# A change to a kernel

A Trainium2 kernel in raw Bass. Each change is traced through the code before it is run; then its result is given, and at the end why.

## The inputs

From the reference program:

~~~python
kernel_name = 'mk_prb_d1_jaxref_r4_38bd3c'
_drawn_inputs = setup_inputs
def setup_inputs(seed: int=0):
    np.random.seed(seed)
    _w = jnp.asarray
    def _L0_attn_setup():
        import jax, jax.numpy as jnp
        import numpy as np
        K_FACTOR = 0.5
        key = jax.random.key(seed)
        k1, k2, k3, k4 = jax.random.split(key, 4)
        B, S, H, I = (1, 512, 1024, 2752)
        x = jax.random.normal(k1, (B, S, H), dtype=jnp.float32)
        w_gate = jax.random.normal(k2, (I, H), dtype=jnp.float32) * 0.02
        w_up = jax.random.normal(k3, (I, H), dtype=jnp.float32) * 0.02
        w_down = jax.random.normal(k4, (H, I), dtype=jnp.float32) * 0.02
        return {'x': x, 'w_gate': w_gate, 'w_up': w_up, 'w_down': w_down}
    _L0_attn_in = _L0_attn_setup()
    def _L0_ffn_setup():
        import jax, jax.numpy as jnp
        import numpy as np
        HID, INT, LAT, NE, K = (1024, 2048, 512, 8, 2)
        LN_EPS = 1e-05
        def _layernorm(x, gamma, beta):
            mu = jnp.mean(x, axis=-1, keepdims=True)
            var = jnp.var(x, axis=-1, keepdims=True)
            return (x - mu) * jax.lax.rsqrt(var + LN_EPS) * gamma + beta
        key = jax.random.key(seed)
        ks = jax.random.split(key, 8)
        s = lambda d: 1.0 / np.sqrt(d)
        return {'hidden_states': jax.random.normal(ks[0], (4, 512, HID), jnp.float32), 'gate_w': jax.random.normal(ks[1], (HID, NE), jnp.float32) * s(HID), 'up_w': jax.random.normal(ks[2], (HID, INT), jnp.float32) * s(HID), 'down_w': jax.random.normal(ks[3], (INT, HID), jnp.float32) * s(INT), 'fc1_w': jax.random.normal(ks[4], (HID, LAT), jnp.float32) * s(HID), 'fc2_w': jax.random.normal(ks[5], (LAT, HID), jnp.float32) * s(LAT), 'expert_w': jax.random.normal(ks[6], (LAT, LAT), jnp.float32), 'ln_gamma': jnp.ones((HID,), jnp.float32), 'ln_beta': jnp.zeros((HID,), jnp.float32)}
    _L0_ffn_in = _L0_ffn_setup()
    _d = {'L0_attn_x': _L0_attn_in['x'], 'L0_attn_w_gate': _L0_attn_in['w_gate'], 'L0_attn_w_up': _L0_attn_in['w_up'], 'L0_attn_w_down': _L0_attn_in['w_down'], 'L0_ffn_gate_w': _L0_ffn_in['gate_w'], 'L0_ffn_up_w': _L0_ffn_in['up_w'], 'L0_ffn_down_w': _L0_ffn_in['down_w'], 'L0_ffn_fc1_w': _L0_ffn_in['fc1_w'], 'L0_ffn_fc2_w': _L0_ffn_in['fc2_w'], 'L0_ffn_expert_w': _L0_ffn_in['expert_w'], 'L0_ffn_ln_gamma': _L0_ffn_in['ln_gamma'], 'L0_ffn_ln_beta': _L0_ffn_in['ln_beta']}
    _x0 = _d['L0_attn_x']
    _d['L0_attn_x'] = jax.random.normal(jax.random.fold_in(jax.random.key(seed), 1), (4, 512, 1024), dtype=_x0.dtype)
    del _x0
    return _d
def setup_inputs(seed=0):
    import zlib
    import numpy as np
    out = dict(_drawn_inputs(seed))
    spreads = {'L0_ffn_ln_gamma': (1.0, 0.2), 'L0_ffn_ln_beta': (0.0, 0.1)}
    factors = {}
    for name, (base, spread) in spreads.items():
        noise = np.random.default_rng([zlib.crc32(name.encode()), seed]).standard_normal(out[name].shape)
        drawn = base * np.exp(spread * noise) if base else spread * noise
        out[name] = jnp.asarray(drawn.astype(out[name].dtype))
    for name, factor in factors.items():
        out[name] = (out[name] * factor).astype(out[name].dtype)
    return out
~~~

## The kernel

This version passes the check below. Parts that the changes do not touch are left out, as marked.

~~~python
from contextlib import ExitStack
import numpy as np
import concourse.bass as bass
from concourse import mybir
F32 = mybir.dt.float32
F32R = mybir.dt.float32r
I32 = mybir.dt.int32
U8 = mybir.dt.uint8
BF16 = mybir.dt.bfloat16
I16 = mybir.dt.int16
ALU = mybir.AluOpType
ACT = mybir.ActivationFunctionType
AX = mybir.AxisListType
P = 128
N = 512
TOKENS, HID = 2048, 1024
GATED, SHARED, LATENT, EXPERTS = 2752, 2048, 512, 8
KEPT = GATED - GATED // 2
EPS = 1e-5
TILES = N // P
BLOCKS = TOKENS // N
HK = HID // P
LK = LATENT // P
GK = -(-GATED // P)
# ... lines 25 to 39 stand in the diff
for _s, (_name, _n) in enumerate(STEPS):
    START[_name], END[_name], SET[_name] = _m, _m + _n - 1, _s % 2
    _m += _n
GRANULES = _m
ENDS = sorted(END.values())
# ... lines 45 to 50 stand in the diff
    FILLED[key] = len(FILLED)
# ... lines 52 to 61 stand in the diff
for _t in range(TILES):
    _fill(("out", 0, _t), _t)
for _t in range(TILES):
    for _h in range(2):
        _fill(("token", _t, _h), 2 * (_t % 2) + _h)
# ... lines 67 to 74 stand in the diff
    bank, use = USE[key]
# ... lines 76 to 102 stand in the diff
            return ctx.enter_context(nc.sbuf_tensor(name, shape, dt))
        def over(name, shape, dt, offset):
            return nc.alloc_sbuf_tensor_at(name, shape, dt, offset=offset)
# ... lines 106 to 122 stand in the diff
        positive = sb("positive", [P, GK, TILES, P], U8)
        rows = sb("rows", [P, 2, HID], F32)
        relu2 = rows[:, :, :].rearrange("p a (b n) -> p (a b) n", n=N)
        gamma_all = sb("gamma_all", [P, HID], F32)
        beta_all = sb("beta_all", [P, HID], F32)
        ident = sb("ident", [P, P], F32)
        junk_v = sb("junk_v", [P, GK, P], U8)
        junk_s = sb("junk_s", [P, GK, P], BF16)
# ... lines 131 to 140 left out
        top = sb("top", [P, TILES, 8], F32)
# ... lines 142 to 147 left out
        banks = [ctx.enter_context(nc.psum_tensor(f"bank{i}", [P, N], F32)) for i in range(8)]
        raw_loaded = [sem(f"raw_loaded{i}") for i in range(RING)]
# ... lines 150 to 152 left out
        hi_ready = sem("hi_ready")
        lo_ready = sem("lo_ready")
        granule_used = sem("granule_used")
        bank_filled = sem("bank_filled")
        bank_emptied = [sem(f"bank_emptied{i}") for i in range(8)]
        operand_hi = sem("operand_hi")
        hidden_lo = sem("hidden_lo")
        silu_done = sem("silu_done")
        signs_done = sem("signs_done")
        mag_ready = sem("mag_ready")
        route_ready = sem("route_ready")
# ... lines 164 to 169 stand in the diff
        prod_ready = sem("prod_ready")
        norm_step = sem("norm_step")
        std_ready = sem("std_ready")
        apply_step = sem("apply_step")
        tokens_ready = sem("tokens_ready")
        stored = sem("stored")
        def source(m):
# ... lines 177 to 193 stand in the diff
            n = P if k < GK - 1 else LAST
            return w_down[k * P:k * P + n, i * N:(i + 1) * N], n, N
        def rows_of(t):
            return rows[:, t % 2, :]
        block = ctx.enter_context(nc.Block())
        @block.sync
# ... lines 200 to 218 stand in the diff
                    load_granule(m + RING)
                    for t in range(TILES):
                        if m == RESIDUAL_LOAD[t]:
                            if t < 2:
                                sp.wait_ge(hidden_lo, (b + 1) * SC * TILES + 1)
                            else:
                                sp.wait_ge(apply_step, b * 4 * TILES + 4 * (t - 1))
                            load_rows(b, t)
                        if m == TOKENS_LOAD[t]:
                            if t < 2:
                                sp.wait_ge(apply_step, b * 4 * TILES + 4 * (t + 3))
# ... lines 230 to 232 left out
                for t in range(TILES):
                    bank, value = emptied(b, ("out", 1, t))
# ... lines 235 to 240 left out
            sp.wait_ge(stored, 16 * (TILES * BLOCKS + 1))
        @block.gpsimd
        def _(pool):
            pool.memset(ident[:, :], 0.0).then_inc(ident_ready, 1)
# ... lines 245 to 274 stand in the diff
                act.activation(std[:, t:t + 1], var[:, t:t + 1], ACT.Sqrt).then_inc(std_ready, 1)
            def count(b, k, n, t):
# ... lines 277 to 281 left out
            def turn_tokens(t, fills):
                for h in range(2):
                    act.wait_ge(bank_filled, fills[h])
                    half = HK // 2
                    act.activation(tok[0][:, h * half:(h + 1) * half, t * P:(t + 1) * P],
                                   banks[2 * (t % 2) + h][:, :].rearrange("p (k n) -> p k n", n=P),
                                   ACT.Copy).then_inc(operand_hi, 1)
            def read_step(b, name):
                kind, i = name
# ... lines 291 to 297 stand in the diff
                        act.wait_ge(bank_filled, filled(b, (*name, t)))
                        if i < GC - 1:
                            act.activation(mag[:, 4 * i:4 * i + 4, t, :],
                                           banks[bank][:, :].rearrange("p (k n) -> p k n", n=P),
                                           ACT.Silu).then_inc(bank_emptied[bank], 1)
                        else:
# ... lines 304 to 313 stand in the diff
                        act.wait_ge(bank_filled, filled(b, (*name, t)))
                        act.activation(relu2[:, t, :], banks[bank][:, :], ACT.Relu).then_inc(bank_emptied[bank], 1)
                        act.wait_ge(bank_emptied[bank], emptied(b, (*name, t))[1])
                        act.activation(hidden[0][:, i % 2 * TILES + t, :], relu2[:, t, :],
                                       ACT.Square).then_inc(operand_hi, 1)
                    if kind == "routed":
                        act.wait_ge(bank_filled, filled(b, (*name, t)))
# ... lines 321 to 332 stand in the diff
                        if m - n in SEARCH_AT:
                            count(b, SEARCH_AT[m - n], n, t)
                    for t in range(TILES):
                        if m == NORM_AT[t]:
                            standard(TILES + 8 * b + t, t)
                        if m == TOKENS_AT[t]:
# ... lines 339 to 349 stand in the diff
                pe.matmul(out, left[0], right[0], start=first, stop=False)
                pe.matmul(out, left[0], right[1], start=False, stop=False)
                return pe.matmul(out, left[1], right[0], start=False, stop=last)
            def wait_bank(b, key):
                bank, value = emptied(b, key)
                pe.wait_ge(bank_emptied[bank], value - 1)
            def turn_token(t):
                for h in range(2):
                    for k in range(HK // 2):
                        last = pe.transpose(banks[2 * (t % 2) + h][:, k * P:(k + 1) * P],
# ... lines 360 to 370 stand in the diff
                m = START[name] + k
                _, n, width = source(m)
                r = m % RING
                pe.wait_ge(lo_ready, b * GRANULES + m + 1)
# ... lines 375 to 385 stand in the diff
                if kind == "out" and i == 0:
                    bank, value = emptied(b, ("turn", 0, k))
                    pe.wait_ge(bank_emptied[bank], value)
                right = [part[0:n, r, 0:width] for part in w]
                for t in range(TILES):
# ... lines 391 to 394 left out
                    if kind in ("gate", "up"):
                        last = product(out[:, 0:width], [p[:, k, s] for p in tok], right, k == 0, k == count - 1)
# ... lines 397 to 407 stand in the diff
                if k < count - 1:
                    last.then_inc(granule_used, 1)
            for s in bank_emptied:
# ... lines 411 to 429 stand in the diff
                            t = TURN_AFTER.index(k)
                            pe.wait_ge(tokens_ready, TILES * (b + 1) + t + 1)
# ... lines 432 to 435 left out
        def _(dve):
# ... lines 437 to 448 left out
            def normalise(e, t, loads):
                dve.wait_ge(rows_loaded[t % 2], 16 * loads)
                moments(e, t, rows_of(t))
                inverse(e, t)
                dve.tensor_scalar(rows_of(t), rows_of(t), mv[:, t, 0:1], rstd[:, t:t + 1], ALU.subtract,
                                  ALU.mult).then_inc(tokens_ready, 1)
            def turn_tokens(t, highs):
                for h in range(2):
                    half = HK // 2
                    bank = 2 * (t % 2) + h
                    s = slice(t * P, (t + 1) * P)
                    dve.wait_ge(operand_hi, highs + h + 1)
# ... lines 461 to 471 stand in the diff
                        bank, value = emptied(b, ("gate", c, t))
                        dve.wait_ge(bank_emptied[bank], value)
# ... lines 474 to 477 left out
                for i, (ks, ns) in enumerate(parts):
                    dve.tensor_scalar(positive[:, ks, :, ns], mag[:, ks, :, ns], 0.0, 2.0, ALU.is_ge,
                                      ALU.mult).then_inc(signs_done, 1)
                    dve.wait_ge(signs_done, b * (GC + 1) + c + i + 1)
                    bits = mag[:, ks, :, ns].bitcast(I32)
                    dve.tensor_scalar(bits, bits, 0x7FFFFFFF, None, ALU.bitwise_and).then_inc(mag_ready, 1)
# ... lines 484 to 493 stand in the diff
                if kind == "gate":
                    read_gate(b, i)
# ... lines 496 to 509 stand in the diff
                        over_bank, over_value = emptied(b, ("routed" if i < 2 else "shared", i % 2, t))
                        dve.wait_ge(bank_emptied[over_bank], over_value)
                        dve.tensor_tensor(acc[:, t, cols], banks[bank][:, :], acc[:, t, cols],
# ... lines 513 to 543 stand in the diff
                dve.wait_ge(search, at)
                dve.scalar_tensor_tensor(out=step[:, :], in0=cnt[:, :], scalar=float(PAD + 1), in1=cand[:, :],
                                         op0=ALU.is_le, op1=ALU.mult).then_inc(search, 1)
# ... lines 547 to 558 left out
            def drop_ties(b):
# ... lines 560 to 574 left out
                with dve.If(excess > 0):
# ... lines 576 to 591 left out
                    for t in range(TILES):
# ... lines 593 to 598 left out
                                                 op0=ALU.is_le, op1=ALU.mult)
                        dve.drain()
# ... lines 601 to 619 stand in the diff
                    dve.wait_ge(bank_filled, filled(b, ("out", i, t)))
# ... lines 621 to 623 left out
            def apply_norm(b, t):
                at = (b * TILES + t) * 4
# ... lines 626 to 633 left out
                dve.tensor_tensor(acc[:, t, :], acc[:, t, :], rows_of(t), ALU.add).then_inc(apply_step, 1)
            dve.sem_inc(norm_step, 1)
# ... lines 636 to 644 stand in the diff
                    if m in READ_AT:
                        read_step(b, READ_AT[m])
# ... lines 647 to 653 stand in the diff
                            settle(b, SEARCH_AT[m] - 1)
                        search_bit(b, SEARCH_AT[m])
# ... lines 656 to 663 stand in the diff
                                bank, value = emptied(b, ("shared", i, t))
                                dve.wait_ge(bank_emptied[bank], value)
# ... lines 666 to 669 left out
                        if m == TOKENS_AT[t]:
# ... lines 671 to 680 stand in the diff
                    if m == OUT1 + RING:
                        add_out(b, 0)
                add_out(b, 1)
def kernel(**inputs):
    import concourse.bacc as bacc
    from concourse.bass_utils import run_bass_kernel_spmd
# ... lines 687 to 702 stand in the diff
~~~

## The check

Each version is built for the chip and then run in the instruction-level simulator with its race detector on. The run must end, and the outputs must be finite and agree with the reference within bounds. A version can fail by a data race, a semaphore race, a deadlock, NaN or inf, wrong values, a read of memory that it has not written, or a refusal by the build. The simulator fills memory that was never written with NaN and refuses most reads of bytes that still belong to an earlier tile.

## Change 1, to the kernel above

~~~diff
--- before.py
+++ after.py
@@ -25,15 +25,15 @@
 LAST = GATED - (GK - 1) * P
 PAD = P - LAST
 GC = -(-GATED // N)
-GATE_TAIL = GATED - (GC - 1) * N
+TAIL = GATED - (GC - 1) * N
 SC = SHARED // N
 RING = 4
 BITS = 31
 STEPS = [(("gate", c), HK) for c in range(GC)]
-STEPS += [(("latent", 0), HK), (("hidden", 0), HK), (("expert", 0), LK), (("hidden", 1), HK),
+STEPS += [(("latent", 0), HK), (("hidden", 0), HK), (("hidden", 1), HK),
           (("routed", 0), LK), (("routed", 1), LK), (("shared", 0), HK), (("shared", 1), HK),
           (("hidden", 2), HK), (("hidden", 3), HK), (("shared", 2), HK), (("shared", 3), HK)]
-STEPS += [(("up", c), HK) for c in range(GC)]
+STEPS += [(("up", c), HK) for c in range(GC - 1)]
 STEPS += [(("out", 0), GK), (("out", 1), GK)]
 START, END, SET = {}, {}, {}
 _m = 0
@@ -45,6 +45,7 @@
 INNER = GRANULES - len(STEPS)
 TURN_AFTER = [5, 9, 13, 17]
 AHEAD = 4
+TURN_LEAD = 5
 FILLED, USE = {}, {}
 USES = [0] * 8
 def _fill(key, bank):
@@ -52,10 +53,11 @@
     USE[key] = (bank, USES[bank])
     USES[bank] += 1
 for _name, _n in STEPS[:-2]:
+    if _name == ("up", GC - 2):
+        for _c in range(AHEAD):
+            _fill(("turn", 0, _c), _c)
     for _t in range(TILES):
         _fill((*_name, _t), 4 * SET[_name] + _t)
-for _c in range(AHEAD):
-    _fill(("turn", 0, _c), 4 + _c % 4)
 for _k in range(GK):
     if _k + AHEAD < GK:
         _fill(("turn", 0, _k + AHEAD), 4 + (_k + AHEAD) % 4)
@@ -67,8 +69,13 @@
 for _t in range(TILES):
     _fill(("out", 1, _t), 4 + _t)
 FILLS = len(FILLED)
-FIRST_FILLS = 2 * TILES
-FIRST_USES = [2, 2, 2, 2, 0, 0, 0, 0]
+FIRST = [("token", 0), ("token", 1), ("weights", 0), ("token", 2), ("token", 3), ("weights", 1)]
+FIRST_AT, _m = {}, 0
+for _key in FIRST:
+    FIRST_AT[_key] = _m
+    _m += 2 if _key[0] == "token" else LK
+FIRST_FILLS = _m
+FIRST_USES = [2, 2, 2, 2, 2, 2, 2, 2]
 def filled(b, key):
     return FIRST_FILLS + b * FILLS + FILLED[key] + 1
 def emptied(b, key):
@@ -76,27 +83,52 @@
     return bank, 1 + FIRST_USES[bank] + b * USES[bank] + use + 1
 def released(b, m):
     return RING + b * INNER + sum(1 for x in range(m + 1) if x not in ENDS)
+UP0, OUT0, OUT1 = START[("up", 0)], START[("out", 0)], START[("out", 1)]
+HIGH_FROM = {"latent": 0, "hidden": LK, "turn": LK + SC * TILES, "token": LK + SC * TILES + GK}
+HIGHS = LK + SC * TILES + GK + 2 * TILES
+def highs(b, kind, n):
+    return 2 * TILES + b * HIGHS + HIGH_FROM[kind] + n
 READ_AT = {END[name] + RING: name for name, _ in STEPS if name[0] not in ("up", "out")}
-READ_UP_AT = {END[("up", c)] + (RING if c < GC - 1 else 1): ("up", c) for c in range(GC)}
-SEARCH_FROM = END[("gate", GC - 1)] + RING + 1
-UP0, OUT0, OUT1 = START[("up", 0)], START[("out", 0)], START[("out", 1)]
-SEARCH_AT = {SEARCH_FROM: 0}
+READ_UP_AT = {END[("up", c)] + (RING if c < GC - 2 else 1): ("up", c) for c in range(GC - 1)}
+SEARCH_AT = {END[("gate", GC - 1)] + RING + 1: 0}
 while len(SEARCH_AT) < BITS:
-    SEARCH_AT[max(SEARCH_AT) + (4 if max(SEARCH_AT) < UP0 else 3)] = len(SEARCH_AT)
-SEARCH_END = max(SEARCH_AT) + 3
-PRODUCT_AT = {max(SEARCH_END + 6 + g, END[("up", g)] + RING + 1): g for g in range(GC - 1)}
-PRODUCT_AT[OUT0 + 1] = GC - 1
+    _last = max(SEARCH_AT)
+    SEARCH_AT[_last + (3 if _last >= UP0 or len(SEARCH_AT) % 2 else 4)] = len(SEARCH_AT)
+SEARCH_FROM, SEARCH_END = min(SEARCH_AT), max(SEARCH_AT) + 3
+MASK_AT = {SEARCH_END + 1: 0, SEARCH_END + 2: 1, SEARCH_END + 3: 2, SEARCH_END + 4: GC - 1}
+MASK_AT[max(SEARCH_END + 5, END[("up", 3)] + RING + 1)] = 3
+MASK_AT[OUT0 + 2] = 4
+GATED_AT = {OUT0 - TURN_LEAD + c: c for c in range(GK)}
+TURNED_AT = {OUT0 - TURN_LEAD + 3 + c: c for c in range(AHEAD)}
+TURNED_AT.update({OUT0 + c: c for c in range(AHEAD, GK)})
+assert len(GATED_AT) == GK and len(MASK_AT) == GC
+SQUARE_AT = {END[("hidden", i)] + RING + 1 + t: (i, t) for i in range(SC) for t in range(TILES)}
+GPSIMD_HI = [m for m in range(SEARCH_FROM, OUT0) if m % 3 == 1]
 NORM_AT = [OUT0 + 2 + 3 * t for t in range(TILES)]
 TOKENS_AT = [OUT0 + 18, OUT0 + 20, OUT1 + 10, OUT1 + 14]
-RESIDUAL_LOAD = [UP0 + 8, UP0 + 9, NORM_AT[0] + 3, NORM_AT[1] + 3]
+RESIDUAL_LOAD = [UP0 + 10, UP0 + 11, NORM_AT[0] + 3, NORM_AT[1] + 3]
 TOKENS_LOAD = [OUT0 + 14, OUT0 + 15, OUT1 + 7, OUT1 + 11]
 VECTOR_TILES = (0, 1)
 SCALAR_TILES = tuple(t for t in range(TILES) if t not in VECTOR_TILES)
 NV, NS = len(VECTOR_TILES), len(SCALAR_TILES)
+def scalar_his(b, m):
+    return b * (GRANULES - len(GPSIMD_HI)) + sum(1 for x in range(m + 1) if x not in GPSIMD_HI)
+def ring_slot_free(eng, raw_loaded, granule_used, bank_filled, b, m):
+    eng.wait_ge(raw_loaded[m % RING], 16 * (b * (GRANULES // RING) + m // RING + 1))
+    before = m - RING
+    if before == -1:
+        eng.wait_ge(bank_filled, FIRST_FILLS + b * FILLS)
+    elif before < 0:
+        eng.wait_ge(granule_used, b * INNER + RING + before + 2)
+    elif before in ENDS:
+        name = next(s for s in END if END[s] == before)
+        eng.wait_ge(bank_filled, filled(b, (*name, TILES - 1)))
+    else:
+        eng.wait_ge(granule_used, released(b, before))
 def searched(k):
     return 1 + k * (3 + NV)
 SEARCHES = searched(BITS) + TILES + 4
-def program(nc, x, w_gate, w_up, w_down, up_w, down_w, fc1_w, expert_w, fc2_w, gamma, beta, y):
+def program(nc, x, w_gate, w_up, w_down, up_w, down_w, fc1_w, expert_w, fc2_w, gamma, beta, routed_w, y):
     ctx = ExitStack()
     with ctx:
         def sb(name, shape, dt):
@@ -106,17 +138,20 @@
         def sem(name):
             return ctx.enter_context(nc.semaphore(name))
         size = GK * TILES * P * 4
-        base = -(-nc.sbuf_base // 32) * 32
-        acc_at, a_at, u_at = base, base + TILES * HID * 4, base + TILES * HID * 4 + size
-        u_size = 4 * HK * N * 4 // 2 + 2 * LK * N * 4
-        sb("regions", [P, (TILES * HID * 4 + size + max(size, u_size)) // 4], F32)
+        acc_at = -(-nc.sbuf_base // 32) * 32
+        a_at = acc_at + TILES * HID * 4
+        u_at = a_at + size
+        sb("regions", [P, (TILES * HID * 4 + 2 * size) // 4], F32)
         acc = over("acc", [P, TILES, HID], F32, acc_at)
         latent = [over(f"latent{i}", [P, LK, N], F32R, acc_at + i * LK * N * 4) for i in range(2)]
         mag = over("mag", [P, GK, TILES, P], F32, a_at)
         prod = over("prod", [P, GK, TILES, P], F32, u_at)
         prod_t = [over("prod_t0", [P, GK, N], F32R, a_at), over("prod_t1", [P, GK, N], F32R, u_at)]
         hidden = [over(f"hidden{i}", [P, HK, N], F32R, u_at + i * HK * N * 4) for i in range(2)]
-        expert = [over(f"expert{i}", [P, LK, N], F32R, u_at + 2 * HK * N * 4 + i * LK * N * 4) for i in range(2)]
+        expert_raw = over("expert_raw", [P, LK, N], F32, a_at)
+        fc2_raw = over("fc2_raw", [P, LK, HID], F32, a_at + LK * N * 4)
+        expert = [over(f"expert{i}", [P, LK, N], F32R, a_at + (3 + i) * LK * N * 4) for i in range(2)]
+        fc2 = [over(f"fc2_{i}", [P, LK, HID], F32R, u_at + i * LK * HID * 4) for i in range(2)]
         tok = [sb(f"tok{i}", [P, HK, N], F32R) for i in range(2)]
         raw = sb("raw", [P, RING, N], F32)
         w = [sb(f"w{i}", [P, RING, N], F32R) for i in range(2)]
@@ -164,6 +199,12 @@
         search = sem("search")
         counted = sem("counted")
         squared = sem("squared")
+        gpsimd_hi = sem("gpsimd_hi")
+        first_loaded = sem("first_loaded")
+        first_hi = sem("first_hi")
+        first_lo = sem("first_lo")
+        first_sum = sem("first_sum")
+        routed_stored = sem("routed_stored")
         kept = sem("kept")
         masked = sem("masked")
         constants_set = sem("constants_set")
@@ -177,17 +218,15 @@
             name = max((s for s in START if START[s] <= m), key=lambda s: START[s])
             (kind, i), k = name, m - START[name]
             if kind in ("gate", "up"):
-                width = N if i < GC - 1 else GATE_TAIL + (EXPERTS if kind == "gate" else 0)
+                width = N if i < GC - 1 else TAIL + EXPERTS + TAIL
                 src = w_gate if kind == "gate" else w_up
                 return src[k * P:(k + 1) * P, i * N:i * N + width], P, width
             if kind == "latent":
                 return fc1_w[k * P:(k + 1) * P, :], P, N
-            if kind == "expert":
-                return expert_w[k * P:(k + 1) * P, :], P, N
             if kind == "hidden":
                 return up_w[k * P:(k + 1) * P, i * N:(i + 1) * N], P, N
             if kind == "routed":
-                return fc2_w[k * P:(k + 1) * P, i * N:(i + 1) * N], P, N
+                return routed_w[k * P:(k + 1) * P, i * N:(i + 1) * N], P, N
             if kind == "shared":
                 k += HK * (i // 2)
                 return down_w[k * P:(k + 1) * P, i % 2 * N:(i % 2 + 1) * N], P, N
@@ -200,19 +239,25 @@
         def _(sp):
             def load_granule(m):
                 src, n, width = source(m % GRANULES)
+                if m == START[("routed", 0)]:
+                    sp.wait_ge(routed_stored, 16)
                 sp.dma_start(raw[0:n, m % RING, 0:width], src).then_inc(raw_loaded[m % RING], 16)
             def load_rows(b, t):
                 sp.dma_start(rows_of(t), x[bass.ds(((b % BLOCKS) * TILES + t) * P, P), :])\
                   .then_inc(rows_loaded[t % 2], 16)
             for t in range(2):
                 load_rows(0, t)
+            sp.dma_start(expert_raw[:, :, :], expert_w.rearrange("(k p) n -> p k n", p=P)).then_inc(first_loaded, 16)
+            sp.dma_start(fc2_raw[:, :, :], fc2_w.rearrange("(k p) n -> p k n", p=P)).then_inc(first_loaded, 16)
             sp.dma_start(gamma_all[:, :], gamma.to_broadcast([P, HID])).then_inc(consts_loaded, 16)
             sp.dma_start(beta_all[:, :], beta.to_broadcast([P, HID])).then_inc(consts_loaded, 16)
             for m in range(RING):
                 load_granule(m)
             for t in range(2, TILES):
-                sp.wait_ge(bank_filled, 2 * (t - 2) + 2)
+                sp.wait_ge(bank_filled, FIRST_AT[("token", t - 2)] + 2)
                 load_rows(0, t)
+            sp.wait_ge(first_sum, 2 * LK)
+            sp.dma_start(routed_w.rearrange("(k p) n -> p k n", p=P), acc[:, :, :]).then_inc(routed_stored, 16)
             with sp.Fori(0, BLOCKS) as b:
                 for m in range(GRANULES):
                     sp.wait_ge(lo_ready, b * GRANULES + m + 1)
@@ -245,30 +290,44 @@
             pool.wait_ge(ident_ready, 1)
             pool.affine_select(out=ident[:, :], in_=ident[:, :], compare_op=ALU.not_equal, fill=1.0,
                                base=0, pattern=[[-1, P]], channel_multiplier=1).then_inc(ident_ready, 1)
+            for k in range(LK):
+                pool.wait_ge(first_hi, 2 * k + 1)
+                pool.tensor_tensor(expert[1][:, k, :], expert_raw[:, k, :], expert[0][:, k, :],
+                                   ALU.subtract).then_inc(first_lo, 1)
+                pool.wait_ge(first_hi, 2 * k + 2)
+                for h in range(2):
+                    s = slice(h * N, (h + 1) * N)
+                    pool.tensor_tensor(fc2[1][:, k, s], fc2_raw[:, k, s], fc2[0][:, k, s],
+                                       ALU.subtract).then_inc(first_lo, 1)
             with pool.Fori(0, BLOCKS) as b:
                 for m in range(GRANULES):
                     _, n, width = source(m)
                     r = m % RING
-                    pool.wait_ge(hi_ready, b * GRANULES + m + 1)
-                    pool.tensor_tensor(w[1][0:n, r, 0:width], raw[0:n, r, 0:width], w[0][0:n, r, 0:width],
-                                       ALU.subtract).then_inc(lo_ready, 1)
+                    words, hi, lo = (v[0:n, r, 0:width] for v in (raw, *w))
+                    if m in GPSIMD_HI:
+                        ring_slot_free(pool, raw_loaded, granule_used, bank_filled, b, m)
+                        pool.drain()
+                        pool.tensor_scalar(hi, words, 1.0, 1.0, ALU.mult, ALU.mult).then_inc(gpsimd_hi, 1)
+                        pool.wait_ge(gpsimd_hi, b * len(GPSIMD_HI) + GPSIMD_HI.index(m) + 1)
+                    else:
+                        pool.wait_ge(hi_ready, scalar_his(b, m))
+                    pool.tensor_tensor(lo, words, hi, ALU.subtract).then_inc(lo_ready, 1)
+                    if m in SQUARE_AT:
+                        i, t = SQUARE_AT[m]
+                        pool.wait_ge(operand_hi, highs(b, "hidden", i * TILES + t + 1))
+                        pool.tensor_tensor(relu2[:, t, :], relu2[:, t, :], relu2[:, t, :],
+                                           ALU.mult).then_inc(squared, 1)
+                    if m in GATED_AT:
+                        c = GATED_AT[m]
+                        pool.wait_ge(masked, (b * GC + c // 4 + 1) * TILES)
+                        pool.tensor_tensor(prod[:, c, :, :], prod[:, c, :, :], mag[:, c, :, :],
+                                           ALU.mult).then_inc(prod_ready, 1)
         @block.scalar
         def _(act):
             def split(b, m):
                 _, n, width = source(m)
                 r = m % RING
-                act.wait_ge(raw_loaded[r], 16 * (b * (GRANULES // RING) + m // RING + 1))
-                before = m - RING
-                if before < 0:
-                    if before == -1:
-                        act.wait_ge(bank_filled, FIRST_FILLS + b * FILLS)
-                    else:
-                        act.wait_ge(granule_used, b * INNER + RING + before + 2)
-                elif before in ENDS:
-                    name = next(s for s in END if END[s] == before)
-                    act.wait_ge(bank_filled, filled(b, (*name, TILES - 1)))
-                else:
-                    act.wait_ge(granule_used, released(b, before))
+                ring_slot_free(act, raw_loaded, granule_used, bank_filled, b, m)
                 act.activation(w[0][0:n, r, 0:width], raw[0:n, r, 0:width], ACT.Copy).then_inc(hi_ready, 1)
             def standard(e, t):
                 act.wait_ge(norm_step, 5 * e + 5)
@@ -291,7 +350,7 @@
                 if kind == "latent":
                     act.wait_ge(stored, 16 * (b * TILES + 1))
                 if kind == "routed" and i == 0:
-                    act.wait_ge(route_ready, b + 1)
+                    act.wait_ge(route_ready, (b + 1) * (TILES + 1))
                 for t in range(TILES):
                     bank = USE[(*name, t)][0]
                     if kind == "gate":
@@ -304,10 +363,9 @@
                             act.activation(mag[:, GK - 2, t, :], banks[bank][:, 0:P], ACT.Silu).then_inc(silu_done, 1)
                             act.activation(mag[:, GK - 1, t, 0:LAST], banks[bank][:, P:P + LAST],
                                            ACT.Silu).then_inc(silu_done, 1)
-                    if kind in ("latent", "expert"):
+                    if kind == "latent":
                         act.wait_ge(bank_filled, filled(b, (*name, t)))
-                        to = latent if kind == "latent" else expert
-                        act.activation(to[0][:, t, :], banks[bank][:, :], ACT.Copy).then_inc(operand_hi, 1)
+                        act.activation(latent[0][:, t, :], banks[bank][:, :], ACT.Copy).then_inc(operand_hi, 1)
                     if kind == "hidden":
                         if t == 0:
                             act.wait_ge(hidden_lo, b * SC * TILES + i * TILES + 1)
@@ -321,12 +379,34 @@
                         act.activation(acc[:, t, i * N:(i + 1) * N], banks[bank][:, :], ACT.Copy,
                                        scale=route[:, t:t + 1]).then_inc(bank_emptied[bank], 1)
             act.sem_inc(stored, 16)
-            for t in range(TILES):
-                standard(t, t)
-                turn_tokens(t, [2 * t + 1, 2 * t + 2])
+            def first_parts(k):
+                act.wait_ge(first_loaded, 32)
+                act.activation(expert[0][:, k, :], expert_raw[:, k, :], ACT.Copy).then_inc(first_hi, 1)
+                act.activation(fc2[0][:, k, :], fc2_raw[:, k, :], ACT.Copy).then_inc(first_hi, 1)
+            def first_copy(h):
+                for t in range(LK):
+                    act.wait_ge(bank_filled, FIRST_AT[("weights", h)] + t + 1)
+                    act.activation(acc[:, t, h * N:(h + 1) * N], banks[4 + t][:, :], ACT.Copy).then_inc(bank_emptied[4 + t], 1)
+            def first_tokens(t):
+                turn_tokens(t, [FIRST_AT[("token", t)] + 1, FIRST_AT[("token", t)] + 2])
+            standard(0, 0)
+            first_parts(0)
+            first_parts(1)
+            standard(1, 1)
+            first_tokens(0)
+            first_parts(2)
+            first_parts(3)
+            first_tokens(1)
+            standard(2, 2)
+            standard(3, 3)
+            first_copy(0)
+            first_tokens(2)
+            first_tokens(3)
+            first_copy(1)
             with act.Fori(0, BLOCKS) as b:
                 for m in range(GRANULES):
-                    split(b, m)
+                    if m not in GPSIMD_HI:
+                        split(b, m)
                     if m in READ_AT:
                         read_step(b, READ_AT[m])
                     for n, t in enumerate(SCALAR_TILES):
@@ -339,11 +419,11 @@
                             standard(TILES + 8 * b + TILES + t, t)
                         if m == OUT1 + TURN_AFTER[t] + RING:
                             turn_tokens(t, [filled(b, ("token", t, h)) for h in range(2)])
-                    if OUT0 <= m < OUT0 + GK:
-                        c = m - OUT0
+                    if m in TURNED_AT:
+                        c = TURNED_AT[m]
                         n = P if c < GK - 1 else LAST
                         act.wait_ge(bank_filled, filled(b, ("turn", 0, c)))
-                        act.activation(prod_t[0][0:n, c, :], banks[4 + c % 4][0:n, :], ACT.Copy).then_inc(operand_hi, 1)
+                        act.activation(prod_t[0][0:n, c, :], banks[USE[("turn", 0, c)][0]][0:n, :], ACT.Copy).then_inc(operand_hi, 1)
         @block.tensor
         def _(pe):
             def product(out, left, right, first, last):
@@ -360,11 +440,11 @@
                                             rows_of(t)[:, (h * HK // 2 + k) * P:(h * HK // 2 + k + 1) * P], ident[:, :])
                     last.then_inc(bank_filled, 1)
             def turn_product(b, c):
+                bank = USE[("turn", 0, c)][0]
                 wait_bank(b, ("turn", 0, c))
-                if c % 4 == 0:
-                    pe.wait_ge(prod_ready, b * GC + c // 4 + 1)
-                for t in range(TILES):
-                    last = pe.transpose(banks[4 + c % 4][:, t * P:(t + 1) * P], prod[:, c, t, :], ident[:, :])
+                pe.wait_ge(prod_ready, b * GK + c + 1)
+                for t in range(TILES):
+                    last = pe.transpose(banks[bank][:, t * P:(t + 1) * P], prod[:, c, t, :], ident[:, :])
                 last.then_inc(bank_filled, 1)
             def granule(b, name, k, count):
                 kind, i = name
@@ -375,11 +455,8 @@
                 if kind == "gate" and i == 0 and k == 0:
                     for t in range(TILES):
                         pe.wait_ge(bank_emptied[t], 1 + FIRST_USES[t] + b * USES[t])
-                if kind == "expert":
+                if kind == "routed" and i == 0:
                     bank, value = emptied(b, ("latent", 0, k))
-                    pe.wait_ge(bank_emptied[bank], value)
-                if kind == "routed":
-                    bank, value = emptied(b, ("expert", 0, k))
                     pe.wait_ge(bank_emptied[bank], value)
                 if kind == "shared":
                     pe.wait_ge(hidden_lo, b * SC * TILES + HK * (i // 2) + k + 2)
@@ -397,11 +474,8 @@
                     elif kind in ("latent", "hidden"):
                         last = product(out[:, :], [p[:, r, s] for p in w], [p[:, k, :] for p in tok],
                                        k == 0, k == count - 1)
-                    elif kind == "expert":
-                        last = product(out[:, :], [p[:, r, s] for p in w], [p[:, k, :] for p in latent],
-                                       k == 0, k == count - 1)
                     else:
-                        left = {"routed": expert, "shared": hidden, "out": prod_t}[kind]
+                        left = {"routed": latent, "shared": hidden, "out": prod_t}[kind]
                         last = product(out[:, :], [p[0:n, k, s] for p in left], right, k == 0, k == count - 1)
                     if k == count - 1:
                         last.then_inc(bank_filled, 1)
@@ -411,19 +485,29 @@
                 pe.sem_inc(s, 1)
             pe.sem_inc(granule_used, RING)
             pe.wait_ge(ident_ready, 2)
-            for t in range(TILES):
-                pe.wait_ge(tokens_ready, t + 1)
-                if t >= 2:
-                    for h in range(2):
-                        pe.wait_ge(bank_emptied[2 * (t % 2) + h], 2)
-                turn_token(t)
+            for kind, i in FIRST:
+                if kind == "token":
+                    pe.wait_ge(tokens_ready, i + 1)
+                    if i >= 2:
+                        for h in range(2):
+                            pe.wait_ge(bank_emptied[2 * (i % 2) + h], 2)
+                    turn_token(i)
+                else:
+                    for k in range(LK):
+                        pe.wait_ge(first_lo, 3 * k + 2 + i)
+                        for t in range(LK):
+                            if k == 0 and i:
+                                pe.wait_ge(bank_emptied[4 + t], 2)
+                            last = product(banks[4 + t][:, :], [p[:, k, t * P:(t + 1) * P] for p in expert],
+                                           [p[:, k, i * N:(i + 1) * N] for p in fc2], k == 0, k == LK - 1)
+                            if k == LK - 1:
+                                last.then_inc(bank_filled, 1)
             with pe.Fori(0, BLOCKS) as b:
                 for name, count in STEPS:
-                    if name == ("out", 0):
-                        for c in range(AHEAD):
-                            turn_product(b, c)
                     for k in range(count):
                         granule(b, name, k, count)
+                        if 0 <= START[name] + k - (OUT0 - TURN_LEAD) < AHEAD:
+                            turn_product(b, START[name] + k - (OUT0 - TURN_LEAD))
                         if name == ("out", 0) and k + AHEAD < GK:
                             turn_product(b, k + AHEAD)
                         if name == ("out", 1) and k in TURN_AFTER:
@@ -461,11 +545,6 @@
                     dve.tensor_tensor(tok[1][:, h * half:(h + 1) * half, s],
                                       banks[bank][:, :].rearrange("p (k n) -> p k n", n=P),
                                       tok[0][:, h * half:(h + 1) * half, s], ALU.subtract).then_inc(bank_emptied[bank], 1)
-            HIGHS = 2 * LK + SC * TILES + GK + 2 * TILES
-            def highs(b, kind, n):
-                first = {"latent": 0, "hidden0": LK, "expert": LK + TILES, "hidden": 2 * LK + TILES,
-                         "turn": 2 * LK + SC * TILES, "token": 2 * LK + SC * TILES + GK}[kind]
-                return 2 * TILES + b * HIGHS + first + n
             def read_gate(b, c):
                 if c < GC - 1:
                     for t in range(TILES):
@@ -484,10 +563,8 @@
             def read_logits(b):
                 for t in range(TILES):
                     bank = USE[("gate", GC - 1, t)][0]
-                    dve.max(top[:, t, :], banks[bank][:, GATE_TAIL:GATE_TAIL + EXPERTS]).then_inc(bank_emptied[bank], 1)
-                for t in range(TILES):
-                    bank, value = emptied(b, ("gate", GC - 1, t))
-                    dve.wait_ge(bank_emptied[bank], value)
+                    dve.max(top[:, t, :], banks[bank][:, TAIL:TAIL + EXPERTS]).then_inc(route_ready, 1)
+                dve.wait_ge(route_ready, b * (TILES + 1) + TILES)
                 dve.tensor_tensor(route[:, :], top[:, :, 0], top[:, :, 1], ALU.add).then_inc(route_ready, 1)
             def read_step(b, name):
                 kind, i = name
@@ -496,14 +573,22 @@
                     if i == GC - 1:
                         read_logits(b)
                         dve.memset(mag[:, GK - 1, :, LAST:P], -1.0).then_inc(mag_ready, 1)
+                        dve.memset(prod[:, GK - 1, :, LAST:P], 0.0).then_inc(mag_ready, 1)
+                        for t in range(TILES):
+                            bank = USE[("gate", GC - 1, t)][0]
+                            for ks, ns, first in ((GK - 2, slice(0, P), TAIL + EXPERTS),
+                                                  (GK - 1, slice(0, LAST), TAIL + EXPERTS + P)):
+                                ins = dve.scalar_tensor_tensor(
+                                    out=prod[:, ks, t, ns], in0=positive[:, ks, t, ns], scalar=-1.0,
+                                    in1=banks[bank][:, first:first + ns.stop], op0=ALU.add, op1=ALU.mult)
+                                ins.then_inc(bank_emptied[bank] if ks == GK - 1 else kept, 1)
                 for t in range(TILES):
                     key = (*name, t)
                     bank, value = USE[key][0], emptied(b, key)[1]
                     cols = slice(i % 2 * N, (i % 2 + 1) * N)
-                    if kind in ("latent", "expert"):
-                        to = latent if kind == "latent" else expert
+                    if kind == "latent":
                         dve.wait_ge(operand_hi, highs(b, kind, t + 1))
-                        dve.tensor_tensor(to[1][:, t, :], banks[bank][:, :], to[0][:, t, :],
+                        dve.tensor_tensor(latent[1][:, t, :], banks[bank][:, :], latent[0][:, t, :],
                                           ALU.subtract).then_inc(bank_emptied[bank], 1)
                     if kind == "shared":
                         dve.wait_ge(bank_filled, filled(b, key))
@@ -513,31 +598,16 @@
                                           ALU.add).then_inc(bank_emptied[bank], 1)
                     if kind == "up":
                         dve.wait_ge(bank_filled, filled(b, key))
-                        if i < GC - 1:
-                            dve.scalar_tensor_tensor(out=prod[:, 4 * i:4 * i + 4, t, :],
-                                                     in0=positive[:, 4 * i:4 * i + 4, t, :], scalar=-1.0,
-                                                     in1=banks[bank][:, :].rearrange("p (k n) -> p k n", n=P),
-                                                     op0=ALU.add, op1=ALU.mult).then_inc(bank_emptied[bank], 1)
-                        else:
-                            dve.scalar_tensor_tensor(out=prod[:, GK - 2, t, :], in0=positive[:, GK - 2, t, :],
-                                                     scalar=-1.0, in1=banks[bank][:, 0:P],
-                                                     op0=ALU.add, op1=ALU.mult).then_inc(kept, 1)
-                            dve.scalar_tensor_tensor(out=prod[:, GK - 1, t, 0:LAST],
-                                                     in0=positive[:, GK - 1, t, 0:LAST], scalar=-1.0,
-                                                     in1=banks[bank][:, P:P + LAST],
-                                                     op0=ALU.add, op1=ALU.mult).then_inc(bank_emptied[bank], 1)
-                if kind == "up" and i == GC - 1:
-                    dve.memset(prod[:, GK - 1, :, LAST:P], 0.0).then_inc(kept, 1)
+                        dve.scalar_tensor_tensor(out=prod[:, 4 * i:4 * i + 4, t, :],
+                                                 in0=positive[:, 4 * i:4 * i + 4, t, :], scalar=-1.0,
+                                                 in1=banks[bank][:, :].rearrange("p (k n) -> p k n", n=P),
+                                                 op0=ALU.add, op1=ALU.mult).then_inc(bank_emptied[bank], 1)
                 if kind == "hidden":
                     for t in range(TILES):
                         n = i % 2 * TILES + t
-                        dve.wait_ge(operand_hi, highs(b, "hidden0" if i == 0 else "hidden",
-                                                      t + 1 if i == 0 else (i - 1) * TILES + t + 1))
-                        dve.tensor_tensor(relu2[:, t, :], relu2[:, t, :], relu2[:, t, :], ALU.mult).then_inc(squared, 1)
                         dve.wait_ge(squared, b * SC * TILES + i * TILES + t + 1)
                         dve.tensor_tensor(hidden[1][:, n, :], relu2[:, t, :], hidden[0][:, n, :],
                                           ALU.subtract).then_inc(hidden_lo, 1)
-            KEPT_STEPS = TILES + 1
             def settle(b, k):
                 at = b * SEARCHES + searched(k) + 1 + NV
                 dve.wait_ge(counted, (b * BITS + k + 1) * NS)
@@ -601,19 +671,16 @@
                         dve.scalar_tensor_tensor(out=mag[:, :, t, :], in0=junk_v[:, :, :], scalar=neg[:, t:t + 1],
                                                  in1=mag[:, :, t, :], op0=ALU.mult, op1=ALU.add)
                     dve.drain()
-            def gated_product(b, g):
+            def mask(b, g):
                 ks = slice(4 * g, min(4 * g + 4, GK))
-                at = b * KEPT_STEPS
-                for t in range(TILES):
-                    bank, value = emptied(b, ("up", g, t))
+                for t in range(TILES):
+                    bank, value = emptied(b, ("up", g, t) if g < GC - 1 else ("gate", g, t))
                     dve.wait_ge(bank_emptied[bank], value)
                     if g == GC - 1:
-                        dve.wait_ge(kept, at + TILES + 1)
+                        dve.wait_ge(kept, (b + 1) * TILES)
                     dve.scalar_tensor_tensor(out=prod[:, ks, t, :], in0=mag[:, ks, t, :], scalar=thr[:, t:t + 1],
                                              in1=prod[:, ks, t, :], op0=ALU.is_ge, op1=ALU.mult)\
                        .then_inc(masked, 1)
-                dve.wait_ge(masked, (b * GC + g + 1) * TILES)
-                dve.tensor_tensor(prod[:, ks, :, :], prod[:, ks, :, :], mag[:, ks, :, :], ALU.mult).then_inc(prod_ready, 1)
             def add_out(b, i):
                 for t in range(TILES):
                     bank = USE[("out", i, t)][0]
@@ -636,9 +703,11 @@
             dve.sem_inc(hidden_lo, 1)
             dve.memset(most[:, :], 0.0).then_inc(constants_set, 1)
             dve.wait_ge(constants_set, 1)
-            for t in range(TILES):
+            normalise(0, 0, 1)
+            for t in range(1, TILES):
                 normalise(t, t, t // 2 + 1)
-                turn_tokens(t, 2 * t)
+                turn_tokens(t - 1, 2 * (t - 1))
+            turn_tokens(TILES - 1, 2 * (TILES - 1))
             dve.wait_ge(consts_loaded, 32)
             with dve.Fori(0, BLOCKS) as b:
                 for m in range(GRANULES):
@@ -647,7 +716,7 @@
                     if m in READ_UP_AT:
                         read_step(b, READ_UP_AT[m])
                     if m == SEARCH_FROM:
-                        dve.wait_ge(mag_ready, (b + 1) * (GC + 2))
+                        dve.wait_ge(mag_ready, (b + 1) * (GC + 3))
                         dve.memset(thr[:, :], 0.0).then_inc(search, 1)
                     if m in SEARCH_AT:
                         if SEARCH_AT[m]:
@@ -656,8 +725,8 @@
                     if m == SEARCH_END:
                         settle(b, BITS - 1)
                         drop_ties(b)
-                    if m in PRODUCT_AT:
-                        gated_product(b, PRODUCT_AT[m])
+                    if m in MASK_AT:
+                        mask(b, MASK_AT[m])
                     for t in range(TILES):
                         if m == NORM_AT[t]:
                             for i in (2, 3):
@@ -671,10 +740,10 @@
                             normalise(TILES + 8 * b + TILES + t, t, 2 + 4 * b + 2 + t // 2 + 1)
                         if m == OUT1 + TURN_AFTER[t] + RING:
                             turn_tokens(t, highs(b, "token", 2 * t))
-                    if OUT0 <= m < OUT0 + GK:
-                        c = m - OUT0
+                    if m in TURNED_AT:
+                        c = TURNED_AT[m]
                         n = P if c < GK - 1 else LAST
-                        bank = 4 + c % 4
+                        bank = USE[("turn", 0, c)][0]
                         dve.wait_ge(operand_hi, highs(b, "turn", c + 1))
                         dve.tensor_tensor(prod_t[1][0:n, c, :], banks[bank][0:n, :], prod_t[0][0:n, c, :],
                                           ALU.subtract).then_inc(bank_emptied[bank], 1)
@@ -687,16 +756,18 @@
     a = {k: np.asarray(v) for k, v in inputs.items()}
     arrays = {
         "x": np.ascontiguousarray(a["L0_attn_x"].reshape(TOKENS, HID)),
-        "w_gate": np.ascontiguousarray(np.concatenate([a["L0_attn_w_gate"].T, a["L0_ffn_gate_w"]], axis=1)),
-        "w_up": np.ascontiguousarray(a["L0_attn_w_up"].T),
+        "w_gate": np.ascontiguousarray(np.concatenate(
+            [a["L0_attn_w_gate"].T, a["L0_ffn_gate_w"], a["L0_attn_w_up"][GATED - TAIL:].T], axis=1)),
+        "w_up": np.ascontiguousarray(a["L0_attn_w_up"][:GATED - TAIL].T),
         "w_down": np.ascontiguousarray(a["L0_attn_w_down"].T),
         "up_w": a["L0_ffn_up_w"], "down_w": a["L0_ffn_down_w"], "fc1_w": a["L0_ffn_fc1_w"],
-        "expert_w": a["L0_ffn_expert_w"], "fc2_w": a["L0_ffn_fc2_w"],
+        "expert_w": a["L0_ffn_expert_w"].T, "fc2_w": a["L0_ffn_fc2_w"],
         "gamma": a["L0_ffn_ln_gamma"].reshape(1, HID), "beta": a["L0_ffn_ln_beta"].reshape(1, HID),
     }
     nc = bacc.Bacc("TRN2", target_bir_lowering=False, num_devices=1)
     args = [nc.dram_tensor(f"{k}_dram", v.shape, F32, kind="ExternalInput").ap() for k, v in arrays.items()]
     y = nc.dram_tensor("y_dram", (TOKENS, HID), F32, kind="ExternalOutput").ap()
-    program(nc, *args, y)
+    routed_w = nc.dram_tensor("routed_w", (LATENT, HID), F32, kind="Internal").ap()
+    program(nc, *args, routed_w, y)
     r = run_bass_kernel_spmd(nc, [{f"{k}_dram": np.ascontiguousarray(v) for k, v in arrays.items()}], core_ids=[0])
     return r.results[0]["y_dram"].reshape(a["L0_attn_x"].shape)
~~~

### Trace

1. The diff in order.
- Constants: `TAIL`, STEPS without "expert" and ("up",5), `TURN_LEAD`, turn fills on banks 0-3.
- Prologue counts: `FIRST`, `FIRST_AT`, `FIRST_FILLS`, `FIRST_USES`.
- Schedules: `highs`, `SEARCH_AT`, `MASK_AT`, `GATED_AT`, `TURNED_AT`, `SQUARE_AT`, `GPSIMD_HI`, `ring_slot_free`.
- SBUF: regions resized; `expert_raw`, `fc2_raw`, `expert`, `fc2` laid over the mag/prod areas.
- Semaphores: `gpsimd_hi`, `first_loaded`, `first_hi`, `first_lo`, `first_sum`, `routed_stored`.
- Sync: two weight loads, a store of acc to `routed_w`, waits on `first_sum` and `routed_stored`.
- GpSimd: low parts, some high parts, squares, gated products.
- Scalar: `first_parts`, `first_copy`, new prologue order. Tensor: weight product in the prologue, early turns.
- Vector: up tail taken from gate 5, `mask`, reordered prologue. Host: arrays and an Internal DRAM tensor.

2. Step numbers. GK = 22, LAST = 64, GC = 6, TAIL = 192. Gates take 0-47, latent 48-55, hidden 0 and 1 56-71, routed 72-79, shared 0 and 1 80-95, hidden 2 and 3 96-111, shared 2 and 3 112-127, up 128-167, out 168-189 and 190-211. GRANULES = 212, a multiple of 4, so the `GRANULES // RING` counts stay exact. Gate 5 has width 192 + 8 + 192 = 392, within one bank, and `w_gate` has 2952 = 2560 + 392 columns.

3. Space. The last term of regions was max(45056, 49152) and is now 45056, so it shrinks by 4096 bytes. In the a area: `expert_raw` 0-8192, `fc2_raw` 8192-24576, `expert` 24576-40960, below 45056. In the u area `fc2` ends at 32768. No overlap among them.

4. Prologue fills. `FIRST_AT`: token0 0, token1 2, weights0 4, token2 8, token3 10, weights1 12; the total is 16. The tensor queue does 2 + 2 + 4 + 2 + 2 + 4 = 16 increments of `bank_filled`. Banks 0-3 get two turns each, banks 4-7 two `first_copy` increments each, which agrees with `FIRST_USES` of all 2.

5. Weight products. Does each part exist before its read? Scalar raises `first_hi` to 2k+1 for expert and 2k+2 for fc2 after `first_loaded` 32. GpSimd raises `first_lo` to 3k+1, 3k+2, 3k+3. Tensor waits `3 * k + 2 + i`: for k=0 that is 2 and 3, for k=3 11 and 12, exactly the half it reads. The second pass waits `bank_emptied[4 + t]` at 2 = the seed 1 plus the first copy. This closes. With `expert_w` transposed on the host, the product is expert times fc2, as intended.

6. Prologue cycle? Vector does normalise 0, normalise 1, turn 0, normalise 2. `standard(2, 2)` sits behind `first_tokens(1)`, which needs only `tokens_ready` 2. Token 2 needs banks 0 and 1 at value 2, given by turn 0 on Vector. `first_copy(0)` needs fills 5 to 8, issued before token 2. No cycle between these three queues.

7. The store of the product. Sync runs
`sp.wait_ge(first_sum, 2 * LK)`
then `sp.dma_start(routed_w..., acc[:, :, :]).then_inc(routed_stored, 16)`.
The wait needs 8. Who increments `first_sum`? The only producer of acc here is `first_copy`, and its increment is `.then_inc(bank_emptied[4 + t], 1)`, 8 instructions in all, none naming `first_sum`. GpSimd's prologue increments `first_lo`; `first_parts` increments `first_hi`; the tensor product increments `bank_filled`; the Vector prologue adds only `turn_tokens` and `normalise`. No `sem_inc(first_sum, ...)` appears either. Could a left-out line do it? `first_sum = sem("first_sum")` is itself an added line, and left-out lines are unchanged from a version where that name did not exist. So the value stays 0 and the wait never passes.

8. What follows from it. Before that wait Sync has issued `load_granule` for 0 to 3 only. Its `sp.Fori` is behind the wait, so granule 4 is never loaded. Scalar at m = 4 waits in `ring_slot_free` on `raw_loaded[0]` at 32, which holds 16. GpSimd then waits for `hi_ready`, Tensor for `lo_ready` 5, and Vector for Scalar's later read of gate 0. Every queue stands. The outcome does not depend on timing.

9. Search and masks. `SEARCH_AT` starts at 52 and ends at 153, so SEARCH_END = 156. `MASK_AT` = {157:0, 158:1, 159:2, 160:5, 164:3, 170:4}. GpSimd waits for `(b * GC + c // 4 + 1) * TILES`: for c = 12 that is 16, which masks 0, 1, 2 and 5 already meet. Is mask 3 then unordered? GpSimd reaches c = 12 at m = 175, which needs granule 171 consumed, and that one waits for turn 3 emptied by Vector at m = 169, after mask 3 at 164. Likewise c = 16 at m = 179 needs granule 175 and turn 7, emptied at Vector's m = 175, after mask 4 at 170. The Trainium skill calls Vector's queue strict FIFO, but does not state that a later increment covers an earlier write. The order rests on that and stays a small doubt, far behind step 8 in time.

10. Early turns. Turns 0 to 3 run after granules 163-166 on banks 0-3, last used by up 3 (END 159, read at 163). Fill order turn 0-3 then up 4 agrees with the table. Turn 4 on bank 4 waits for the up 4 read at m = 168. `prod_t1` chunk c overlies prod chunk c, written only after its transpose. These close.

11. Early tail. At m = 51 Vector writes prod chunks 20 and 21, at 40960-45056 of the u area; hidden ends at 32768. The previous block's `prod_t1` reads precede gate 5's fill on the tensor queue. `mask` waits `kept` at 4 per block, matching four `kept` increments. Closed.

12. Operands. GpSimd's new operands are all SBUF; Vector's new two-input reads take one PSUM tensor at most. Nothing here asks for a refusal.

13. Weighing. The wait on `first_sum` at 8 has no increment at all and is met in the prologue, on every schedule. The mask count of step 9 would matter only past granule 170, which is never reached. The forecast is a hang, with Sync stuck before its loop.

Verdict before the run: it deadlocks (chance of passing: 2 in 100).

### Result

The version deadlocked.

~~~text
DeadlockException: Deadlock detected!
simulate(): machine quiescent with 30 timeline(s) still parked — deadlock:
  core 0 I-1129: parked on SemWait { wait: SyncWait { sync_type: semaphore, id: 108, ant_name: Some("hi_ready"), wait_mode: sem_ge_reg, wait_value: None, wait_reg: Some("Pool_tmp_1126") }, receive_overhead_ns: 35 }
  core 0 I-2550: parked on SemWait { wait: SyncWait { sync_type: semaphore, id: 100, ant_name: Some("raw_loaded0"), wait_mode: sem_ge_reg, wait_value: None, wait_reg: Some("Activation_tmp_2546") }, receive_overhead_ns: 4 }
  core 0 I-4730: parked on SemWait { wait: SyncWait { sync_type: semaphore, id: 109, ant_name: Some("lo_ready"), wait_mode: sem_ge_reg, wait_value: None, wait_reg: Some("PE_tmp_4727") }, receive_overhead_ns: 29 }
  core 0 I-82: parked on SemWait { wait: SyncWait 
~~~

## Trying a fix

Steps 7 and 8 found it: I-2550 (Activation, raw_loaded0), I-1129 (Pool, hi_ready) and I-4730 (PE, lo_ready) starve behind Sync; the text is cut at I-82. Sync needs proof of all eight copies; bank_emptied 4 to 7 at 3 already gives it, leaving first_sum unneeded.

~~~diff
--- before.py
+++ after.py
@@ -204,5 +204,4 @@
         first_hi = sem("first_hi")
         first_lo = sem("first_lo")
-        first_sum = sem("first_sum")
         routed_stored = sem("routed_stored")
         kept = sem("kept")
@@ -257,5 +256,6 @@
                 sp.wait_ge(bank_filled, FIRST_AT[("token", t - 2)] + 2)
                 load_rows(0, t)
-            sp.wait_ge(first_sum, 2 * LK)
+            for t in range(LK):
+                sp.wait_ge(bank_emptied[4 + t], 1 + FIRST_USES[4 + t])
             sp.dma_start(routed_w.rearrange("(k p) n -> p k n", p=P), acc[:, :, :]).then_inc(routed_stored, 16)
             with sp.Fori(0, BLOCKS) as b:
~~~

Each of banks 4 to 7 receives the seed 1 and two copy increments, so 3 is reached only when acc is whole. Gate 1 waits for the same 3 before refilling, so later increments follow the counted ones. Rows 2 and 3 are loaded before the wait, so no cycle forms. The risks are the latent writes over acc, ordered after the store's reads only through later loads, and the mask order of step 9. A pass is likely. Chance of passing: 84 in 100.

The patched version deadlocked.

~~~text
DeadlockException: Deadlock detected!
simulate(): machine quiescent with 31 timeline(s) still parked — deadlock:
  core 0 I-10354: parked on SemWait { wait: SyncWait { sync_type: semaphore, id: 126, ant_name: Some("search"), wait_mode: sem_ge_reg, wait_value: None, wait_reg: Some("Activation_tmp_3132") }, receive_overhead_ns: 4 }
  core 0 I-10445: parked on DeviceAcquire { device: Engine { engine: DVE, component: WAIT_STAGE }, role: OTHER, parts: DeviceParts { mask: 65535, mode: 0 } }
  core 0 I-1484: parked on SemWait { wait: SyncWait { sync_type: semaphore, id: 108, ant_name: Some("hi_ready"), wait_mode: sem_ge_reg, wait_value: None, wait_reg: Some("Pool_tmp_1481") }, receive_overhead_ns: 35 }
  core 0 I-1486: parked on DeviceAcquire { device: Engine { engine: Pool, component: WAIT_STAGE }, role: OTHER, parts: DeviceParts { mask: 65535, mode: 0 } }
[cut]
~~~

### A second try, on top of the first

The first fault is gone: the queues now stand inside the loop. Activation (I-10354) waits on search, Pool (I-1484) on hi_ready; I-10445 shows only that Vector's wait stage is taken, and the text is cut. At 67 Vector waits for all four squares of hidden 0; the fourth is Pool's at 71 and needs Scalar's high part 71. Scalar stops at 69 in the count of bit 5, which Vector issues only after 67. SQUARE_AT set this off. Vector must take each low part at its square's step. By the same reading, acc overlies latent, and Scalar writes routed 0 into acc at 79 while routed 1 still reads latent; it needs routed 1's fill. Masks run 0, 1, 2, 5, 3, 4, which Pool's count ignores. The latent write also takes an explicit wait on routed_stored.

~~~diff
--- before.py
+++ after.py
@@ -320,5 +320,6 @@
                     if m in GATED_AT:
                         c = GATED_AT[m]
-                        pool.wait_ge(masked, (b * GC + c // 4 + 1) * TILES)
+                        order = [MASK_AT[x] for x in sorted(MASK_AT)]
+                        pool.wait_ge(masked, (b * GC + order.index(c // 4) + 1) * TILES)
                         pool.tensor_tensor(prod[:, c, :, :], prod[:, c, :, :], mag[:, c, :, :],
                                            ALU.mult).then_inc(prod_ready, 1)
@@ -350,6 +351,8 @@
                 if kind == "latent":
                     act.wait_ge(stored, 16 * (b * TILES + 1))
+                    act.wait_ge(routed_stored, 16)
                 if kind == "routed" and i == 0:
                     act.wait_ge(route_ready, (b + 1) * (TILES + 1))
+                    act.wait_ge(bank_filled, filled(b, ("routed", 1, TILES - 1)))
                 for t in range(TILES):
                     bank = USE[(*name, t)][0]
@@ -603,10 +606,9 @@
                                                  in1=banks[bank][:, :].rearrange("p (k n) -> p k n", n=P),
                                                  op0=ALU.add, op1=ALU.mult).then_inc(bank_emptied[bank], 1)
-                if kind == "hidden":
-                    for t in range(TILES):
-                        n = i % 2 * TILES + t
-                        dve.wait_ge(squared, b * SC * TILES + i * TILES + t + 1)
-                        dve.tensor_tensor(hidden[1][:, n, :], relu2[:, t, :], hidden[0][:, n, :],
-                                          ALU.subtract).then_inc(hidden_lo, 1)
+            def hidden_low(b, i, t):
+                n = i % 2 * TILES + t
+                dve.wait_ge(squared, b * SC * TILES + i * TILES + t + 1)
+                dve.tensor_tensor(hidden[1][:, n, :], relu2[:, t, :], hidden[0][:, n, :],
+                                  ALU.subtract).then_inc(hidden_lo, 1)
             def settle(b, k):
                 at = b * SEARCHES + searched(k) + 1 + NV
@@ -714,4 +716,6 @@
                     if m in READ_AT:
                         read_step(b, READ_AT[m])
+                    if m in SQUARE_AT:
+                        hidden_low(b, *SQUARE_AT[m])
                     if m in READ_UP_AT:
                         read_step(b, READ_UP_AT[m])
~~~

At 68 + t Vector now needs only Pool's step 68 + t, hence Scalar's high part there, whose earlier counts need searches Vector already issued. The other three hidden groups close alike. Scalar's wait at 79 needs granule 79, whose high part Pool makes itself, so it closes. Masks 3 and 4 come at 164 and 170, before Pool's 175 and 179. Later steps have never run, so a further hidden race is the main risk. Chance of passing: 76 in 100.

The patched version passed the check.

The pass confirms that both hangs are cured; the patched version was not run on a chip. The `routed` 1 wait, the `routed_stored` wait and the mask count were not tested alone, so no run proves them needed. Scalar gives up reading `routed` 0 before `routed` 1 is filled. The second try speaks of Scalar's high part at each step 68 + t; at 70, a step in `GPSIMD_HI`, Pool makes the high part itself, and the step still closes. The body of `count` is left out, so its place in the second cycle is likely, read from the message and the call `count(b, SEARCH_AT[m - n], n, t)`.

## Why change 1 failed

A wait for a positive value on a semaphore that nothing increments never passes; the code itself shows this for `first_sum`. Before the change Sync had neither that wait nor a store of `acc` to `routed_w` to make.

The second fault has its own rule. A queue may not wait, ahead of an instruction that it has yet to issue, for work that another queue can do only after that instruction. Before the change Vector squared `relu2` itself, waiting only for `operand_hi`, which Scalar raises in the same step. No search stood between that wait and its producer. The change gave the squares to GpSimd one step at a time, while Vector still took all four low parts in one step. The patched version takes one low part in the step of its square.

A chip would hang as well: the Trainium skill's page on debugging hangs lists unsatisfiable semaphore waits as a usual cause of a hang.

The trace in hindsight. The verdict was right, and steps 7 and 8 decided it. The trace did not look past it at the squares: it names `SQUARE_AT` in step 1 and never sets it against Vector's read at 67. So a second deadlock showed only once the first was mended, before the masks of step 9 were reached. The trace also never sets the new `"routed": latent` against `acc`, which lies over `latent`. By the printed lines, Scalar's copies of `routed` 0 into `acc` at 79 waited only for `route_ready` and the fills of `routed` 0, so nothing kept them behind the reads of `latent` by `routed` 1. Both hangs came before that step, so no run showed this race. Step 9's doubt, that masks 0, 1, 2 and 5 already make 16 for `c = 12`, is real as a count. The patched version counts by mask order, so its pass does not settle whether the old count would have raced; the ordering through granule 171 rests on printed waits (`ring_slot_free` and the tensor queue's wait for turn `k` before `out` granule `k`).

To carry over. When a change adds a semaphore and a wait on it, find the instruction that increments it and count to the awaited value. If the producer already increments another semaphore, as `first_copy` does here, check which of the two the wait names. When work moves to another queue at later steps, as the squares do, follow each wait on it through every queue that it needs, and go on past the first hang found.
